# A change to a kernel

A Trainium2 kernel in Tile. Each change is traced through the code before it is run; then its result is given, and at the end why.

## The inputs

The reference program's inputs, by name, type and shape:

~~~text
x: float32 [6250, 256]
src: int32 [100000]
dst: int32 [100000]
edge_weight: float32 [100000]
L0_mix_Wqkv: float32 [768, 256]
L0_mix_bqkv: float32 [768]
L0_mix_Wproj: float32 [256, 256]
L0_mix_bproj: float32 [256]
L0_mix_temperature: float32 [1, 8, 1, 1]
L0_ffn_gate_w: float32 [256, 16]
L0_ffn_gate_b: float32 [16]
L0_ffn_w1: float32 [16, 256, 512]
L0_ffn_b1: float32 [16, 512]
L0_ffn_w2: float32 [16, 512, 256]
L0_ffn_b2: float32 [16, 256]
L0_ffn_gamma: float32 [256]
L0_ffn_beta: float32 [256]
~~~

## The kernel

This version passes the check below. Parts that the changes do not touch are left out, as marked.

~~~python
from contextlib import ExitStack
import concourse.bass as bass
import concourse.tile as tile
from concourse import mybir
from concourse.bass import ds
from concourse.masks import make_identity
from concourse._compat import with_exitstack
F32 = mybir.dt.float32
BF16 = mybir.dt.bfloat16
I32 = mybir.dt.int32
U32 = mybir.dt.uint32
AF = mybir.ActivationFunctionType
ALU = mybir.AluOpType
AX = mybir.AxisListType
PSUM = bass.MemoryType.PSUM
DRAM = bass.MemoryType.DRAM
P = 128
LN_EPS = 1e-5
NORM_EPS = 1e-12
GRP = 4
# ... lines 21 to 26 left out
def gps_kernel(ctx: ExitStack, tc: tile.TileContext, x, src, dst, ew, wqkvT, bqkv, wprojT, bproj,
               temp, gate_w, gate_b, wpack, b2, gamma, beta, out):
    nc = tc.nc
    N, C = x.shape
    H = temp.shape[1]
    D = C // H
    NE = gate_w.shape[1]
    ROW = wpack.shape[1]
    KC = C // P
    FF = next(f for f in range(P, 8192, P) if KC * f + (f // P) * C + f // P == ROW)
    NF = FF // P
    EP, EC = src.shape
    NT = (N + P - 1) // P
    CHM = n_chunks(2 * N, NE)
    SCALE = float(D) ** 0.25
    ND = D // 2 + 1
    NQ = ND * D
    FW = NQ + D + 1
    HH = P // D
    NF2 = H // HH
    FPC = P // D
    NJ = (ND - 1) // FPC
    MAIN = (ND - 1) * D
    TAIL = FW - MAIN
    KG0 = NF2 * TAIL
    HD = D // 2
    assert MAIN == 512 and NJ * FPC == ND - 1 and KG0 + NF2 * (P + 1) <= 512
    NS = EC // COLS
    HC = COLS // 2
    LIST = (SUB + 1) * P
    BROW = LIST + RUN
    NROW = 2 * NT * BROW + P * RUN
    assert EC == NS * COLS and NT <= 64 and EP < P and EP > 96 and N < 2 ** 13
    assert C == KC * P and HH * D == P and NF2 == KC and GRP * P == 512
    def rows_of(t):
        return min(P, N - t * P)
    groups = [list(range(g, min(g + GRP, NT))) for g in range(0, NT, GRP)]
    def rows_dma(eng, dram, sb, g, store):
        full = [t for t in g if rows_of(t) == P]
        if full:
            d = dram[full[0] * P:(full[-1] + 1) * P, :].rearrange("(t p) c -> p t c", p=P)
            s = sb[:, :len(full), :]
            eng.dma_start(d, s) if store else eng.dma_start(s, d)
        for t in g:
            r = rows_of(t)
            if r < P:
                d, s = dram[t * P:t * P + r, :], sb[:r, t - g[0], :]
                eng.dma_start(d, s) if store else eng.dma_start(s, d)
    const = ctx.enter_context(tc.tile_pool(name="const", bufs=1))
    dram = ctx.enter_context(tc.tile_pool(name="dram", bufs=1, space=DRAM))
    big = ctx.enter_context(tc.tile_pool(name="big", bufs=1))
# ... lines 78 to 85 stand in the diff
    acc = big.tile([P, NT, C], F32, name="acc")
    def early(o, dtype=F32):
        return acc.rearrange("p t c -> p (t c)")[:, o * EC:(o + 1) * EC].bitcast(dtype)
    srci, dstl, ewf, tmpi, lanf, dstf = (early(i, t) for i, t in enumerate((I32, I32, F32, I32, F32, F32)))
    nc.sync.dma_start(srci[:EP], src)
    nc.scalar.dma_start(dstl[:EP], dst)
    nc.scalar.dma_start(ewf[:EP], ew)
    ident = const.tile([P, P], F32, name="ident")
    make_identity(nc, ident)
    ones = const.tile([P, P], F32, name="ones")
    nc.vector.memset(ones, 1.0)
    before = const.tile([P, P], F32, name="before")
    nc.gpsimd.affine_select(out=before, in_=ones, pattern=[[1, P]], base=0, channel_multiplier=-1,
                            compare_op=ALU.is_gt, fill=0.0)
    iota = const.tile([P, P], F32, name="iota")
    nc.gpsimd.iota(iota, pattern=[[1, P]], base=0, channel_multiplier=0,
                   allow_small_or_imprecise_dtypes=True)
    pidx = const.tile([P, 1], F32, name="pidx")
    nc.gpsimd.iota(pidx, pattern=[[0, 1]], base=0, channel_multiplier=1,
                   allow_small_or_imprecise_dtypes=True)
    zeros = const.tile([P, 512], F32, name="zeros")
    nc.vector.memset(zeros, 0.0)
    wq = acc[:, NT - 2 * 3:, :].rearrange("p t c -> p (t c)").rearrange("p (k f) -> p k f", k=KC)
    bq = acc[:, NT - 3 * 3:NT - 2 * 3, :].rearrange("p t c -> p (t c)")
    nc.sync.dma_start(wq, wqkvT.rearrange("(k p) f -> p k f", p=P))
    wp = const.tile([P, KC, C], F32, name="wp")
    nc.sync.dma_start(wp, wprojT.rearrange("(k p) f -> p k f", p=P))
    gw = const.tile([P, KC, NE], F32, name="gw")
    nc.sync.dma_start(gw, gate_w.rearrange("(k p) f -> p k f", p=P))
    def row_bcast(v, n, name, t=None):
        if t is None:
            t = const.tile([P, n], F32, name=name)
        nc.sync.dma_start(t, bass.AP(tensor=v.tensor, offset=v.offset, ap=[[0, P], [1, n]]))
        return t
    row_bcast(bqkv, 3 * C, "bq", bq)
    bp = row_bcast(bproj, C, "bp")
    gb = row_bcast(gate_b, NE, "gb")
    gam = row_bcast(gamma, C, "gam")
    bet = row_bcast(beta, C, "bet")
    fac = const.tile([P, 2, H], F32, name="fac")
    nc.sync.dma_start(fac[:, 0], bass.AP(tensor=temp.tensor, offset=temp.offset, ap=[[0, P], [1, H]]))
    nc.vector.tensor_scalar(fac[:, 0], fac[:, 0], SCALE, None, op0=ALU.mult)
    nc.vector.memset(fac[:, 1], SCALE)
    eps = const.tile([P, 2, H], F32, name="eps")
    nc.vector.memset(eps[:, 0], NORM_EPS / SCALE)
    nc.vector.memset(eps[:, 1], NORM_EPS)
    NTE = NT + (-NT) % GRP
# ... lines 133 to 140 stand in the diff
    widx = const.tile([P, CHM], I32, name="widx")
    gidx = const.tile([P, CHM], I32, name="gidx")
    sidx = const.tile([P, CHM], I32, name="sidx")
    jidx = const.tile([P, CHL * WBUF], F32, name="jidx")
    nc.gpsimd.iota(jidx, pattern=[[1, CHL * WBUF]], base=0, channel_multiplier=0,
                   allow_small_or_imprecise_dtypes=True)
    jlane = const.tile([P, CHL, WBUF], F32, name="jlane")
    nc.gpsimd.iota(jlane, pattern=[[1, CHL], [0, WBUF]], base=0, channel_multiplier=0,
                   allow_small_or_imprecise_dtypes=True)
    pone = const.tile([P, 1], F32, name="pone")
    nc.vector.tensor_scalar(pone, pidx, 1.0, None, op0=ALU.add)
    cone = const.tile([P, 2 * NT], F32, name="cone")
    nc.gpsimd.iota(cone, pattern=[[1, 2 * NT]], base=1, channel_multiplier=0,
                   allow_small_or_imprecise_dtypes=True)
    assert P <= 256 and 2 * NT <= 256
# ... lines 156 to 162 stand in the diff
    onesb = const.tile([P, P], BF16, name="onesb")
    nc.vector.memset(onesb, 1.0)
    ctr = const.tile([P, D + D], F32, name="ctr")
    nc.vector.tensor_add(ctr[:, :D], ident[:, 0:D], ident[:, D:2 * D])
    nc.vector.tensor_add(ctr[:, :D], ctr[:, :D], ident[:, 2 * D:3 * D])
    nc.vector.tensor_add(ctr[:, :D], ctr[:, :D], ident[:, 3 * D:4 * D])
    nc.vector.tensor_copy(ctr[:, D:], ctr[:, :D])
    pair = const.tile([P, ND - 1, D], F32, name="pair")
    c0 = ctr[:, :]
    nc.vector.tensor_tensor(
        pair, bass.AP(tensor=c0.tensor, offset=c0.offset, ap=[c0.ap[0], [0, ND - 1], [1, D]]),
        bass.AP(tensor=c0.tensor, offset=c0.offset, ap=[c0.ap[0], [1, ND - 1], [1, D]]), op=ALU.add)
    nc.vector.tensor_copy(pair[:, 0, :], ctr[:, :D])
    pairf = pair.rearrange("p d i -> p (d i)")
    idv = ident.rearrange("p (h c) -> p h c", c=D)
    half = const.tile([P, HH, HD], F32, name="half")
    nc.vector.tensor_add(half, idv[:, :, :HD], idv[:, :, HD:])
    headof = const.tile([P, HH], F32, name="headof")
    nc.vector.tensor_reduce(headof, idv, AX.X, ALU.add)
    headof2 = const.tile([P, HH], F32, name="headof2")
    nc.vector.tensor_reduce(headof2, ident.rearrange("p (a h c) -> p h a c", h=HH, c=HD), AX.XY, ALU.add)
    blk1 = const.tile([P, HH, D], F32, name="blk1")
    nc.vector.tensor_copy(blk1, headof[:, :, None].to_broadcast([P, HH, D]))
    s4 = const.tile([P, 1], F32, name="s4")
    nc.vector.memset(s4, SCALE ** 4)
    qT = [hold[:, GRP * g:GRP * (g + 1), :].rearrange("p t c -> p (t c)")
          .rearrange("p (k n) -> p k n", k=KC) for g in range(len(groups))]
    wsq = const.tile([P, NF2, NJ, P], F32, name="wsq")
    wtl = const.tile([NF2 * HH * HD, NF2, P], F32, name="wtl")
    wlin = const.tile([P, NF2, P], F32, name="wlin")
    wden = const.tile([P, NF2, P], F32, name="wden")
    wcol = const.tile([P, 2, NF2], F32, name="wcol")
    def stats(mv, i, src_ap, r, pool):
        st = pool.tile([P, 6], F32, name="bst", bufs=3)
        nc.vector.bn_stats(st[:r], src_ap)
# ... lines 198 to 207 left out
        o = once[:r, h0:h0 + HH, :]
        nc.vector.tensor_tensor(
            bass.AP(tensor=f.tensor, offset=f.offset,
                    ap=[[f.ap[0][0], r], [FW, HH], [D, ND], [1, D]]),
            bass.AP(tensor=o.tensor, offset=o.offset,
                    ap=[o.ap[0], [o.ap[1][0], HH], [0, ND], [1, D]]),
            bass.AP(tensor=e.tensor, offset=e.offset,
                    ap=[e.ap[0], [e.ap[1][0], HH], [1, ND], [1, D]]),
            op=ALU.mult)
        nc.scalar.copy(f[:r, :, NQ:NQ + D], e[:, :, 0:D])
    nodes = ctx.enter_context(ExitStack())
    edge = nodes.enter_context(tc.tile_pool(name="edge", bufs=1))
    pgn = nodes.enter_context(tc.tile_pool(name="pgnn", bufs=1, space=PSUM))
    dsti = edge.tile([P, NT, SUB], I32, name="dsti")
    lane = edge.tile([P, NT, SUB], F32, name="lane")
    wedge = edge.tile([P, NT, SUB], F32, name="wedge")
    okf = edge.tile([P, 1], F32, name="okf")
    flag = edge.tile([1, 2], I32, name="flag")
    per = 2 * NROW // P
    assert NROW * 2 == per * P
    for e in es_d:
        v = e.rearrange("(p n) -> p n", p=P)
        for o in range(0, per, 2048):
            n = min(2048, per - o)
            z = bass.AP(tensor=zeros.tensor, offset=zeros.offset,
                        ap=[zeros.ap[0], [0, n // 512], [1, 512]]) if n % 512 == 0 else None
            if z is not None:
                nc.gpsimd.dma_start(v[:, o:o + n].rearrange("p (a b) -> p a b", b=512), z)
            else:
                for q in range(o, o + n, 512):
                    m = min(512, o + n - q)
                    nc.gpsimd.dma_start(v[:, q:q + m], zeros[:, :m])
    srt = ExitStack()
    sp = srt.enter_context(tc.tile_pool(name="sort", bufs=1))
# ... lines 242 to 252 stand in the diff
    nc.vector.tensor_copy(binf[:EP], tmpi[:EP])
    nc.vector.tensor_scalar(tmpi[:EP], srci[:EP], P - 1, None, op0=ALU.bitwise_and)
    nc.vector.tensor_copy(lanf[:EP], tmpi[:EP])
    nc.vector.tensor_copy(dstf[:EP], dstl[:EP])
    nc.vector.scalar_tensor_tensor(rec[:EP, :, 0], dstf[:EP], float(P), lanf[:EP], op0=ALU.mult,
                                   op1=ALU.add)
    nc.scalar.copy(rec[:EP, :, 1], ewf[:EP])
    rank = sp.tile([P, EC], F32, name="rank")
    pick = sp.tile([P, NS + 1], BF16, name="pick")
    isrow = sp.tile([P, 1], F32, name="isrow")
    nc.vector.tensor_scalar(isrow, pidx, float(EP), None, op0=ALU.is_equal)
    nc.vector.tensor_copy(pick, isrow.to_broadcast([P, NS + 1]))
    live = sp.tile([P, 1], F32, name="live")
    base = sp.tile([P, 1], F32, name="base")
    upper = sp.tile([P, 1], F32, name="upper")
    spare = sp.tile([P, 1], F32, name="spare")
    nc.vector.tensor_scalar(upper, pidx, 64.0, None, op0=ALU.is_ge)
    nc.vector.scalar_tensor_tensor(spare, upper, -64.0, pidx, op0=ALU.mult, op1=ALU.add)
    nc.vector.tensor_scalar(live, spare, float(NT), None, op0=ALU.is_lt)
    nc.vector.scalar_tensor_tensor(base, upper, float(NT), spare, op0=ALU.mult, op1=ALU.add)
    nc.vector.tensor_scalar(base, base, float(BROW), None, op0=ALU.mult)
    nc.vector.tensor_scalar(spare, pidx, float(RUN), float(2 * NT * BROW), op0=ALU.mult, op1=ALU.add)
    nc.vector.tensor_sub(base, base, spare)
    nc.vector.tensor_mul(base, base, live)
    nc.vector.tensor_add(base, base, spare)
    nc.vector.tensor_scalar(base, base, 2.0, None, op0=ALU.mult)
    nc.vector.tensor_scalar(live, live, -2.0, None, op0=ALU.mult)
    nc.vector.scalar_tensor_tensor(base, live, -float(LIST), base, op0=ALU.mult, op1=ALU.add)
    room = sp.tile([P, 1], F32, name="room")
    nc.vector.memset(room, float(LIST))
    OHB = 5
    ohs, ohfs, crows = [], [], []
    for i in range(OHB):
        ohs.append(sp.tile([P, COLS * NT + 16], BF16, name=f"oh{i}"))
# ... lines 287 to 291 left out
    nc.tensor.matmul(cum, ones, zeros, start=True, stop=False, skip_group_check=True)
    rks, crs, ros, runs, idxs = {}, {}, {}, {}, {}
    def hot(s):
        oh = ohs[s % OHB]
        nc.vector.tensor_tensor(
            oh[:EP, :COLS * NT].rearrange("p (c b) -> p c b", b=NT),
            iota[:EP, None, :NT].to_broadcast([EP, COLS, NT]),
# ... lines 299 to 317 left out
    def place(s):
        rk, oh = rks.pop(s), ohs[s % OHB]
# ... lines 320 to 325 left out
        nc.vector.tensor_tensor(ohr[:EP], iota[:EP, None, :RUN].to_broadcast([EP, COLS, RUN]),
# ... lines 327 to 332 left out
    def collect(s):
        cr, ohf = crs.pop(s), ohfs[s % OHB]
# ... lines 335 to 342 left out
    def evict(s):
        run = sp.tile([P, 2 * RUN], F32, name="run", bufs=4)
        nc.scalar.copy(run, ros.pop(s))
        idx = sp.tile([P, 1], I32, name="idx", bufs=4)
        left = sp.tile([P, 1], F32, name="left", bufs=4)
        nc.scalar.activation(left, cum[:, s:s + 1], AF.Relu, scale=-1.0, bias=room)
        nc.scalar.activation(idx, left, AF.Identity, scale=live, bias=base)
        runs[s], idxs[s] = run, idx
    def scatter(s):
        e = es_d[s % 2]
        nc.gpsimd.indirect_dma_start(
            out=e.rearrange("(n k) -> n k", k=2 * RUN),
            out_offset=bass.IndirectOffsetOnAxis(ap=idxs.pop(s), axis=1), in_=runs.pop(s), in_offset=None)
    lns = {}
    def norm_load(g):
        xg = sp.tile([P, GRP, C], F32, name="xl", bufs=3)
        rows_dma(nc.sync, x, xg, g, False)
        mv = sp.tile([P, GRP, 2], F32, name="mvl", bufs=3)
        if rows_of(g[-1]) < P:
            nc.vector.memset(mv, 1.0)
        lns[g[0]] = xg, mv
    def norm_stats(t):
        xg, mv = lns[t - t % GRP]
        stats(mv, t % GRP, xg[:rows_of(t), t % GRP, :], rows_of(t), sp)
    def norm_out(g):
        xg, mv = lns.pop(g[0])
        n = len(g)
        rows_dma(nc.sync, xb_d, xg, g, True)
        std = sp.tile([P, GRP], F32, name="std", bufs=2)
# ... lines 372 to 375 left out
        nc.vector.reciprocal(std[:, :n], std[:, :n])
        nb = sp.tile([P, GRP], F32, name="nb", bufs=2)
        nc.vector.scalar_tensor_tensor(nb[:, :n], mv[:, :n, 0], -1.0, std[:, :n], op0=ALU.mult,
                                       op1=ALU.mult)
        xo = sp.tile([P, GRP, C], F32, name="xo", bufs=2)
        for i, t in enumerate(g):
            yield
            r = rows_of(t)
            nc.scalar.activation(xo[:r, i, :], xg[:r, i, :], AF.Identity, scale=std[:r, i:i + 1],
# ... lines 385 to 387 left out
    def piece():
        while pieces:
# ... lines 390 to 392 left out
            except StopIteration:
                pieces.pop(0)
    with tc.manual_schedule():
        norm_load(groups[0])
        for s in range(NS + 5):
# ... lines 398 to 412 left out
            if s % 2 == 0 and s // 2 < NT:
                t = s // 2
                if t % GRP == 0 and t // GRP + 1 < len(groups):
                    norm_load(groups[t // GRP + 1])
                norm_stats(t)
                if t == groups[t // GRP][-1]:
                    pieces.append(norm_out(groups[t // GRP]))
# ... lines 420 to 436 left out
    def unpack(b0, n):
# ... lines 438 to 448 left out
        both = gp.tile([P, 7, SUB], I32, name="both", bufs=2)
        nc.vector.tensor_copy(both[:, :n], r[:, :, :, 0])
        nc.vector.tensor_scalar(dsti[:, s, :], both[:, :n], 7, None, op0=ALU.logical_shift_right)
        nc.vector.tensor_scalar(both[:, :n], both[:, :n], P - 1, None, op0=ALU.bitwise_and)
# ... lines 453 to 458 left out
    def fetch(j):
        b, o = divmod(j, SUB)
        m = gp.tile([P, C], F32, name="msg", bufs=10)
        nc.gpsimd.indirect_dma_start(
            out=m, out_offset=None, in_=xn_d,
            in_offset=bass.IndirectOffsetOnAxis(ap=dsti[:, b, o:o + 1], axis=0))
        s = gp.tile([P, P], F32, name="sel", bufs=10)
        nc.vector.tensor_scalar(s, iota, lane[:, b, o:o + 1], wedge[:, b, o:o + 1], op0=ALU.is_equal,
                                op1=ALU.mult)
        msgs[j] = m, s
    def seg(n, ahead=8):
        state["owed"] += n
        while state["owed"] > 0:
# ... lines 472 to 475 left out
            while state["f"] < min(j + ahead + 1, CHE):
                f = state["f"]
                if f % SUB == 0 and batches and batches[0][0] <= f // SUB + 2:
                    unpack(*batches.pop(0))
                fetch(f)
                state["f"] += 1
            m, s = msgs.pop(j)
# ... lines 483 to 487 left out
            if o == SUB - 1:
                r = rows_of(b)
                nc.scalar.copy(acc[:r, b, :], state["ps"][:r])
# ... lines 491 to 497 left out
    for b in range(NF2 + 1):
        nc.tensor.matmul(gram[:, b, :], ones, zeros[:, :512], start=True, stop=False,
# ... lines 500 to 507 left out
    def qkv_load(g):
        xa = work.tile([P, GRP, C], F32, name="xa", bufs=2)
        rows_dma(nc.sync, xn_d, xa, g, False)
        xas[g[0]] = xa
    def turn_x(t):
        r, i = rows_of(t), t % GRP
        if i == 0 and t + GRP < NT:
            qkv_load(groups[t // GRP + 1])
        xTs[t] = transposed(work, pgw, xas[t - i][:r, i, :], r, "xT", "tp")
    def qkv(t):
        r, xT = rows_of(t), xTs.pop(t)
# ... lines 519 to 525 left out
    def biased(t):
        r, o = rows_of(t), qkvs.pop(t)
# ... lines 528 to 533 left out
    def norms(t):
        r, sq = rows_of(t), nrms[t]
# ... lines 536 to 538 left out
    def scaled(t):
        r, nrm, qk = rows_of(t), nrms.pop(t), qks.pop(t)
        nc.vector.tensor_tensor(nrm[:r], nrm[:r], eps[:r].rearrange("p a h -> p (a h)"), op=ALU.max)
        nc.vector.reciprocal(nrm[:r], nrm[:r])
        nc.vector.tensor_mul(nrm[:r], nrm[:r], fac[:r].rearrange("p a h -> p (a h)"))
        ext = work.tile([P, H, D + D // 2], F32, name="ext")
        nc.vector.tensor_mul(ext[:r, :, :D], qk[:r, H:, :], nrm[:r, H:, None].to_broadcast([r, H, D]))
        once = pgw.tile([P, H, D], F32, name="once")
        nc.scalar.copy(once[:r], ext[:r, :, :D])
        nc.scalar.copy(ext[:r, :, D:], ext[:r, :, :D // 2])
        exts[t] = ext, once
        nc.scalar.copy(kns[t % 2][:r, :, :P].rearrange("p f (h d) -> p f h d", d=D),
                       ext[:r, :, :D].rearrange("p (f h) d -> p f h d", f=NF2))
        qn = qns[t] = work.tile([P, H, D], F32, name="qn")
        nc.vector.tensor_mul(qn[:r], qk[:r, :H, :], nrm[:r, :H, None].to_broadcast([r, H, D]))
    def turn_q(t):
        r, gi, i, qn = rows_of(t), t // GRP, t % GRP, qns.pop(t)
# ... lines 556 to 560 left out
    def products(t, hf):
        features(fts[hf], exts[t][1], exts[t][0], hf * HH, rows_of(t))
    def totals(t, hf):
        r, last, vt, f = rows_of(t), t == NT - 1, vts[t], fts[hf]
# ... lines 565 to 573 left out
    def gram_tile(t):
# ... lines 575 to 588 left out
        if t + 1 < NT:
            scaled(t + 1)
# ... lines 591 to 594 left out
    with tc.manual_schedule():
        qkv_load(groups[0])
# ... lines 597 to 602 left out
        scaled(0)
        turn_q(0)
        for t in range(NT):
            if t % 3 == 1 and t // 3 < NE:
                e = t // 3
                nc.sync.dma_start(wp_d[e * P:(e + 1) * P, :ROW], wpack[e * P:(e + 1) * P, :])
                nc.sync.dma_start(wp_d[e * P:(e + 1) * P, ROW:],
# ... lines 610 to 614 left out
    with tc.If(fv > 0):
        with tc.tile_pool(name="all", bufs=1) as ap_, tc.tile_pool(name="all_p", bufs=1, space=PSUM) as app:
            s0 = ap_.tile([P, EC], I32, name="s0")
            d0 = ap_.tile([P, EC], I32, name="d0")
# ... lines 619 to 626 left out
            icol = ap_.tile([P, COLS], I32, name="icol")
            with tc.For_i(0, NT, 1) as fb:
                nc.sync.dma_start(fsum, xb_d[ds(fb * P, P), :])
                with tc.For_i(0, EC, COLS) as fc:
# ... lines 631 to 634 left out
                    for k in range(COLS):
                        fm = ap_.tile([P, C], F32, name="fm", bufs=2)
                        nc.gpsimd.indirect_dma_start(
                            out=fm[:EP], out_offset=None, in_=xn_d,
                            in_offset=bass.IndirectOffsetOnAxis(ap=icol[:EP, k:k + 1], axis=0))
                        fs = ap_.tile([P, P], F32, name="fs", bufs=2)
                        nc.vector.tensor_scalar(fs[:EP], iota[:EP], fcol[:EP, 0, k:k + 1],
# ... lines 642 to 648 left out
    with tc.If(lv > 0):
        with tc.tile_pool(name="last", bufs=1) as lp_, tc.tile_pool(name="last_p", bufs=1, space=PSUM) as lpp_:
            with tc.For_i(0, NT, 1) as fb:
# ... lines 652 to 654 left out
                for i, e in enumerate(es_d):
# ... lines 656 to 661 left out
                li = lp_.tile([P, 3], I32, name="li")
                nc.vector.tensor_copy(li[:, 0:1], lr[:, 0:1])
                nc.vector.tensor_scalar(li[:, 1:2], li[:, 0:1], 7, None, op0=ALU.logical_shift_right)
                nc.vector.tensor_scalar(li[:, 2:3], li[:, 0:1], P - 1, None, op0=ALU.bitwise_and)
# ... lines 666 to 669 left out
                nc.gpsimd.indirect_dma_start(
                    out=lm, out_offset=None, in_=xn_d,
                    in_offset=bass.IndirectOffsetOnAxis(ap=li[:, 1:2], axis=0))
                ls_ = lp_.tile([P, P], F32, name="ls_")
                nc.vector.tensor_scalar(ls_, iota, lf[:, 0:1], lf[:, 1:2], op0=ALU.is_equal, op1=ALU.mult)
# ... lines 675 to 683 left out
    with tc.tile_pool(name="pw", bufs=2, space=PSUM) as pw:
# ... lines 685 to 738 left out
    def base_load(gi):
        if gi < len(groups):
            xg = work.tile([P, GRP, C], F32, name="xg", bufs=2)
            g = groups[gi]
# ... lines 743 to 749 left out
    def start_group(gi):
        g = groups[gi]
        w = sum(rows_of(t) for t in g)
        ps = pb.tile([P, 512], F32, name="fp", bufs=4)
# ... lines 754 to 756 left out
        return dict(gi=gi, g=g, w=w, q=qT[gi], tail=square(ps, w), qf={}, rec={}, y={},
                    oT=work.tile([P, KC, 512], F32, name="oT"))
    def sums_of(G, hf, j):
        w, out = G["w"], []
        for h in range(HH):
            ps = pb.tile([P, 512], F32, name="fp", bufs=4)
# ... lines 763 to 789 left out
    def inverse(G, hf):
# ... lines 791 to 796 left out
        for c in range(0, w, P):
            nc.vector.reciprocal(t[:, c:min(c + P, w)], t[:, c:min(c + P, w)])
    def project(G, i):
        t = G["g"][i]
        r, xg = rows_of(t), xbs[G["gi"]]
# ... lines 802 to 808 left out
        if i == 0:
            G["mv"] = work.tile([P, GRP, 2], F32, name="mv")
            if rows_of(G["g"][-1]) < P:
                nc.vector.memset(G["mv"], 1.0)
        nc.vector.tensor_add(hold[:r, t, :], hold[:r, t, :], acc[:r, t, :])
# ... lines 814 to 816 left out
    def los(t, n):
        t0 = groups[-1][0]
        rows = acc[:, t:t + n, :] if t < t0 else lolast[:, t - t0:t - t0 + n, :]
        return rows.rearrange("p t c -> p (t c)").bitcast(BF16).rearrange("p (c f l) -> p c f l", f=2, l=P)
    due = []
    def split():
        if not due:
            return
        g, rank_, m = due.pop(0)
        ri = work.tile([P, 2, 2 * GRP], I32, name="ri", bufs=1)
# ... lines 827 to 829 left out
        nc.vector.tensor_scalar(ri[:, 1, :m], ri[:, 0, :m], P - 1, None, op0=ALU.bitwise_and)
        lf = work.tile([P, 2 * GRP], F32, name="lf", bufs=1)
        nc.vector.tensor_copy(lf[:, :m], ri[:, 1, :m])
        o = los(g[0], len(g))
        nc.vector.tensor_tensor(o[:, :, 0, :], iota[:, None, :].to_broadcast([P, m, P]),
                                lf[:, :m, None].to_broadcast([P, m, P]), op=ALU.is_equal)
        nc.vector.tensor_tensor(o[:, :, 1, :], o[:, :, 0, :],
                                cone[:, 2 * g[0]:2 * g[0] + m, None].to_broadcast([P, m, P]), op=ALU.mult)
        nc.vector.tensor_scalar(o[:, :, 0, :], o[:, :, 0, :], pone, None, op0=ALU.mult)
    def gate(G):
        g, n, mv = G["g"], len(G["g"]), G["mv"]
        rstd = work.tile([P, GRP], F32, name="rstd")
        nc.vector.tensor_scalar(rstd[:, :n], mv[:, :n, 1], LN_EPS, None, op0=ALU.add)
        nc.scalar.activation(rstd[:, :n], rstd[:, :n], AF.Sqrt)
        yield
        nc.vector.reciprocal(rstd[:, :n], rstd[:, :n])
        nb = work.tile([P, GRP], F32, name="nb")
        nc.vector.scalar_tensor_tensor(nb[:, :n], mv[:, :n, 0], -1.0, rstd[:, :n], op0=ALU.mult,
                                       op1=ALU.mult)
        i8 = work.tile([P, GRP, 8], U32, name="i8")
        def normed(i):
            r, t = rows_of(g[i]), g[i]
            nc.scalar.activation(acc[:r, t, :], hold[:r, t, :], AF.Identity, scale=rstd[:r, i:i + 1],
                                 bias=nb[:r, i:i + 1])
        yield
        normed(0)
        for i, t in enumerate(g):
            r = rows_of(t)
            yield
            tp = pb.tile([P, KC, P], F32, name="tp", tag="gt")
            for k in range(KC):
                nc.tensor.transpose(tp[:, k, :r], acc[:r, t, k * P:(k + 1) * P], ident[:r, :r])
            xT = work.tile([P, KC, P], F32, name="xT", bufs=1)
            nc.scalar.copy(xT[:, :, :r], tp[:, :, :r])
            if i + 1 < n:
                normed(i + 1)
# ... lines 866 to 875 stand in the diff
                nc.tensor.matmul(lg[:r], xT[:, k, :r], gw[:, k, :], start=k == 0, stop=k == KC - 1)
            ls = work.tile([P, NE], F32, name="ls")
            nc.vector.tensor_add(ls[:r], lg[:r], gb[:r])
# ... lines 879 to 885 stand in the diff
            if a < b:
                r = rows_of(g[b - 1])
                nc.vector.tensor_copy(i2[:r, a:b, :], i8[:r, a:b, 0:2])
                nc.vector.tensor_tensor(
                    ohall[:r, g[a]:g[b - 1] + 1, :, :],
                    iota[:r, None, None, :NE].to_broadcast([r, b - a, 2, NE]),
                    i2[:r, a:b, :, None].to_broadcast([r, b - a, 2, NE]), op=ALU.is_equal)
        yield
        rk = pb.tile([P, 2 * GRP + 1, NE], F32, name="rk", tag="gt")
        oh = ohall.rearrange("p t k e -> p (t k) e")[:, 2 * g[0]:, :]
        m = 2 * n
        nc.tensor.matmul(rk[:, :m + 1, :], beforeb, oh[:, 0:m + 1, :], start=True, stop=False,
                         skip_group_check=True)
        for k in range(1, m + 1):
            nc.tensor.matmul(rk[:, k:m + 1, :], onesb, oh[:, 0:m + 1 - k, :], start=False, stop=k == m,
                             skip_group_check=True)
        rt = work.tile([P, 2 * GRP + 1, NE], F32, name="rt", bufs=1)
        yield
        tot = const.tile([P, NE], F32, name=f"tot{len(tots)}")
        nc.vector.tensor_tensor(rt[:, :m + 1, :], rk[:, :m + 1, :],
                                tots[-1][:, None, :].to_broadcast([P, m + 1, NE]), op=ALU.add)
        nc.vector.tensor_copy(tot, rt[:, m, :])
        tots.append(tot)
        nc.vector.tensor_tensor(rt[:, :m, :], rt[:, :m, :], oh[:, :m, :], op=ALU.mult)
        rank_ = rankm[:, g[0]:g[-1] + 1, :].rearrange("p t k -> p (t k)")
        nc.vector.tensor_reduce(rank_, rt[:, :m, :], AX.X, ALU.add)
        due.append((g, rank_, m))
    gates = []
    def tick():
        while gates:
            try:
                next(gates[0])
                return True
            except StopIteration:
                gates.pop(0)
        return False
    with tc.manual_schedule():
        base_load(0)
        prev = last = None
        for gi in range(len(groups)):
            G = start_group(gi)
            for hf in range(NF2):
                for j in range(NJ):
# ... lines 929 to 938 left out
                    if prev and 0 <= i < len(prev["g"]):
                        project(prev, i)
                        if i == len(prev["g"]) - 1:
                            gates.append(gate(prev))
                            xbs.pop(prev["gi"])
# ... lines 944 to 963 left out
    wts = [wtp.tile([P, WROW], F32, name=f"wt{b}") for b in range(WBUF)]
    def weights(j):
        nc.gpsimd.indirect_dma_start(
            out=wts[j % WBUF], out_offset=None, in_=wp_d,
            in_offset=bass.IndirectOffsetOnAxis(ap=widx[:, j:j + 1], axis=0),
            bounds_check=NE * P - 1, oob_is_err=False)
    with tc.tile_pool(name="list", bufs=1) as lp, tc.tile_pool(name="list_p", bufs=1, space=PSUM) as lpp, \
            tc.manual_schedule():
        nci = lp.tile([P, NE], I32, name="nci")
        nc.vector.tensor_scalar(nci, tots[-1], float(P - 1), None, op0=ALU.add)
        nc.vector.tensor_scalar(nci, nci, 7, None, op0=ALU.logical_shift_right)
        nchunk = lp.tile([P, NE], F32, name="nchunk")
        nc.vector.tensor_copy(nchunk, nci)
        cend = lp.tile([P, NE], F32, name="cend")
        nc.vector.tensor_tensor_scan(cend, nchunk, zeros[:, :NE], 0.0, op0=ALU.add, op1=ALU.add)
        base = lp.tile([P, NE], F32, name="base")
        nc.vector.tensor_sub(base, cend, nchunk)
        baseb = lp.tile([P, NE], BF16, name="baseb")
        nc.vector.tensor_scalar(baseb, base, 2.0, None, op0=ALU.add)
        ob = lp.tile([P, NTP, NE], BF16, name="ob")
        nc.vector.tensor_tensor(ob, ohall[:, :NT].rearrange("p t k e -> p (t k) e"),
                                baseb[:, None, :].to_broadcast([P, NTP, NE]), op=ALU.mult)
        hif = lp.tile([P, NTP], F32, name="hif")
        nc.vector.tensor_reduce(hif, ob, AX.X, ALU.add)
        nc.vector.scalar_tensor_tensor(hif, hif, -2.0, rankhi, op0=ALU.add, op1=ALU.add)
        held = lp.tile([P, CHL * WBUF], F32, name="held")
        nc.vector.tensor_scalar(held, jidx, cend[:, NE - 1:NE], None, op0=ALU.is_lt)
        lanes = lp.tile([P, 3, WBUF], F32, name="lanes")
        nc.vector.tensor_reduce(lanes[:, 0], held.rearrange("p (i l) -> p l i", l=WBUF), AX.X, ALU.add)
        nc.vector.tensor_tensor_scan(lanes[:, 1], lanes[:, 0], zeros[:, :WBUF], 0.0, op0=ALU.add, op1=ALU.add)
        nc.vector.tensor_sub(lanes[:, 2], lanes[:, 1], lanes[:, 0])
        cidx = lp.tile([P, CHL, WBUF], F32, name="cidx")
        nc.vector.tensor_tensor(cidx, jlane, lanes[:, 2][:, None, :].to_broadcast([P, CHL, WBUF]), op=ALU.add)
        cidx = cidx.rearrange("p i l -> p (i l)")
        full = lp.tile([P, CHL * WBUF], F32, name="full")
        nc.vector.scalar_tensor_tensor(full, cidx, 1.0, held, op0=ALU.add, op1=ALU.mult)
        nc.vector.tensor_scalar(full, full, -1.0, None, op0=ALU.add)
        pls = [lpp.tile([P, CHM], F32, name=f"pl{i}") for i in range(2)]
        BAT = 14
        for c0 in range(0, NTP, BAT):
            w = min(BAT, NTP - c0)
            hi1 = lp.tile([P, BAT, CHM], BF16, name="hi1", bufs=2)
            nc.vector.tensor_tensor(hi1[:, :w], full[:, None, :CHM].to_broadcast([P, w, CHM]),
                                    hif[:, c0:c0 + w, None].to_broadcast([P, w, CHM]), op=ALU.is_equal)
            for c in range(c0, c0 + w):
                o = los(c // 2, 1)[:, c % 2]
                for i in range(2):
                    nc.tensor.matmul(pls[i], o[:, i, :], hi1[:, c - c0, :], start=c == 0, stop=c == NTP - 1)
            if c0 == 0:
                ends = lp.tile([P, NE + 1], F32, name="ends")
                nc.vector.tensor_mul(ends[:NE, :NE], cend[:NE], ident[:NE, :NE])
                nc.vector.tensor_reduce(ends[:NE, NE:], ends[:NE, :NE], AX.X, ALU.add)
                ge = lp.tile([P, CHM], F32, name="ge")
                nc.vector.tensor_scalar(ge[:NE], cidx[:NE, :CHM], ends[:NE, NE:], None, op0=ALU.is_ge)
                pe = lpp.tile([P, CHM], F32, name="pe")
                nc.tensor.matmul(pe, ones[:NE, :], ge[:NE], start=True, stop=True)
                ef = lp.tile([P, CHM], F32, name="ef")
                nc.vector.tensor_scalar(ef, pe, float(NE - 1), float(P), op0=ALU.min, op1=ALU.mult)
                nc.vector.tensor_scalar(widx, ef, pidx, None, op0=ALU.add)
                same = lp.tile([P, CHM], F32, name="same")
                nc.vector.tensor_tensor(same[:, WBUF:], ef[:, WBUF:], ef[:, :CHM - WBUF], op=ALU.is_equal)
                nc.vector.scalar_tensor_tensor(same[:, WBUF:], same[:, WBUF:], float(NE * P), ef[:, WBUF:],
                                               op0=ALU.mult, op1=ALU.add)
                nc.vector.tensor_scalar(widx[:, WBUF:], same[:, WBUF:], pidx, None, op0=ALU.add)
                for j in range(WBUF - 1):
                    weights(j)
        ent = lp.tile([P, 2, CHM], F32, name="ent")
# ... lines 1031 to 1040 stand in the diff
        B1 = W2 + NF * C
# ... lines 1042 to 1048 stand in the diff
        def turn(j, k):
            if k == 0:
                xTs[j] = pm.tile([P, KC, P], F32, name="tp"), mp.tile([P, KC, P], F32, name="xcT")
            ps, t = xTs[j]
            nc.tensor.transpose(ps[:, k, :], xcs[j][:, k * P:(k + 1) * P], ident)
            if k == KC - 1:
                nc.scalar.copy(t, ps)
        def hidden(j, f):
            wt, xT = wts[j % WBUF], xTs[j][1]
            if f == 0:
                hTs[j] = mp.tile([P, NF, P], F32, name="hT", bufs=2)
            ph = pm.tile([P, P], F32, name="ph", bufs=4)
            for k in range(KC):
                nc.tensor.matmul(ph, wt[:, k * FF + f * P:k * FF + (f + 1) * P], xT[:, k, :], start=k == 0,
                                 stop=k == KC - 1)
            nc.scalar.activation(hTs[j][:, f, :], ph, AF.Relu, bias=wt[:, B1 + f:B1 + f + 1])
# ... lines 1065 to 1091 stand in the diff
                    hidden(j, f)
                if j + 1 < CHM and f < KC:
                    turn(j + 1, f)
                lag, part = divmod(f + NF // 2, NF)
                if 0 <= j - 1 + lag < CHM:
                    result(j - 1 + lag, part)
                if f == 0 and j + AHEAD < CHM:
                    tokens(j + AHEAD)
                if f == NF // 2 - 1:
                    if j + WBUF - 1 < CHM:
                        weights(j + WBUF - 1)
                    if j:
                        back(j - 1)
            if j % 2 == 0 and j // 2 < NT:
                r, t = rows_of(j // 2), j // 2
# ... lines 1107 to 1139 stand in the diff
            rstd = fp.tile([P, GRP], F32, name="rstd", bufs=3)
            nc.vector.tensor_scalar(rstd[:, :n], mv[:, :n, 1], LN_EPS, None, op0=ALU.add)
            nc.scalar.activation(rstd[:, :n], rstd[:, :n], AF.Sqrt)
            outs[gi] = z, mv, rstd
        def normed(gi):
            g, (z, mv, rstd) = groups[gi], outs[gi]
            n = len(g)
            nc.vector.reciprocal(rstd[:, :n], rstd[:, :n])
            nb = fp.tile([P, GRP], F32, name="nb", bufs=3)
            nc.vector.scalar_tensor_tensor(nb[:, :n], mv[:, :n, 0], -1.0, rstd[:, :n], op0=ALU.mult,
                                           op1=ALU.mult)
            for i, t in enumerate(g):
                r = rows_of(t)
                nc.scalar.activation(z[:r, i, :], z[:r, i, :], AF.Identity, scale=rstd[:r, i:i + 1],
                                     bias=nb[:r, i:i + 1])
                nc.gpsimd.tensor_tensor(z[:r, i, :], z[:r, i, :], gam[:r], op=ALU.mult)
        def finish(gi):
            g, z = groups[gi], outs.pop(gi)[0]
            n, r = len(g), rows_of(g[-1])
            for a, b, r in [(0, n, P)] if r == P else [(0, n - 1, P), (n - 1, n, r)]:
# ... lines 1160 to 1179 stand in the diff
def kernel(x, src, dst, edge_weight, L0_mix_Wqkv, L0_mix_bqkv, L0_mix_Wproj, L0_mix_bproj,
           L0_mix_temperature, L0_ffn_gate_w, L0_ffn_gate_b, L0_ffn_w1, L0_ffn_b1, L0_ffn_w2,
           L0_ffn_b2, L0_ffn_gamma, L0_ffn_beta):
    import numpy as np
    import concourse.bacc as bacc
    from concourse.bass_utils import run_bass_kernel_spmd
    a = {k: np.asarray(v) for k, v in dict(
        x=x, src=src, dst=dst, ew=edge_weight, wqkv=L0_mix_Wqkv, bqkv=L0_mix_bqkv,
        wproj=L0_mix_Wproj, bproj=L0_mix_bproj, temp=L0_mix_temperature, gate_w=L0_ffn_gate_w,
        gate_b=L0_ffn_gate_b, w1=L0_ffn_w1, b1=L0_ffn_b1, w2=L0_ffn_w2, b2=L0_ffn_b2,
        gamma=L0_ffn_gamma, beta=L0_ffn_beta).items()}
    e, c, f = a["w1"].shape
    es = _edge_shape(a["src"].size)
    wpack = np.concatenate([
        a["w1"].reshape(e, c // P, P, f).transpose(0, 2, 1, 3).reshape(e * P, -1),
        a["w2"].reshape(e, f // P, P, c).transpose(0, 2, 1, 3).reshape(e * P, -1),
        a["b1"].reshape(e, f // P, P).transpose(0, 2, 1).reshape(e * P, -1)], axis=1)
    ins = [
        ("x", a["x"]), ("src", a["src"].reshape(es)), ("dst", a["dst"].reshape(es)),
        ("ew", a["ew"].reshape(es)), ("wqkvT", a["wqkv"].T), ("bqkv", a["bqkv"][None]),
        ("wprojT", a["wproj"].T), ("bproj", a["bproj"][None]), ("temp", a["temp"].reshape(1, -1)),
        ("gate_w", a["gate_w"]), ("gate_b", a["gate_b"][None]), ("wpack", wpack), ("b2", a["b2"]),
        ("gamma", a["gamma"][None]), ("beta", a["beta"][None])]
    nc = bacc.Bacc("TRN2", target_bir_lowering=False, num_devices=1)
    arrays, args = {}, []
    for name, v in ins:
        v = np.ascontiguousarray(v)
        arrays[f"in_{name}"] = v
        args.append(nc.dram_tensor(f"in_{name}", v.shape, mybir.dt.from_np(v.dtype),
                                   kind="ExternalInput").ap())
    args.append(nc.dram_tensor("out_0", a["x"].shape, F32, kind="ExternalOutput").ap())
    with tile.TileContext(nc) as tc:
        gps_kernel(tc, *args)
    r = run_bass_kernel_spmd(nc, [arrays], core_ids=[0])
    return r.results[0]["out_0"]
~~~

## The check

Each version is built for the chip and then run in the instruction-level simulator with its race detector on. The run must end, and the outputs must be finite and agree with the reference within bounds. A version can fail by a data race, a semaphore race, a deadlock, NaN or inf, wrong values, a read of memory that it has not written, or a refusal by the build. The simulator fills memory that was never written with NaN and refuses most reads of bytes that still belong to an earlier tile. Tile gives a tile its slot at its first write; tiles of one tag take their slots in the order in which the code first writes them, while other ready work may be reordered; a deadlock over slots is found when the kernel is built.

## Change 1, to the kernel above

~~~diff
--- before.py
+++ after.py
@@ -78,8 +78,9 @@
     xn_d = dram.tile([N, C], F32, name="xn_d")
     xb_d = dram.tile([NT * P, C], F32, name="xb_d")
     es_d = [dram.tile([2 * NROW], F32, name=f"es{i}_d") for i in range(2)]
-    ln_d = dram.tile([1 + NT * P, C], F32, name="ln_d")
-    ys_d = dram.tile([1 + 2 * NT * P + P, C], F32, name="ys_d")
+    LROW = C + 4
+    ln_d = dram.tile([1 + NT * P, LROW], F32, name="ln_d")
+    ys_d = dram.tile([1 + NT * P + P, C], F32, name="ys_d")
     WROW = ROW + C
     wp_d = dram.tile([NE * P, WROW], F32, name="wp_d")
     hold = big.tile([P, GRP * len(groups), C], F32, name="hold")
@@ -133,8 +134,8 @@
     ohall = const.tile([P, NTE, 2, NE], BF16, name="ohall")
     nc.gpsimd.memset(ohall, 0.0)
     rankm = const.tile([P, NT, 2], F32, name="rankm")
-    top = const.tile([P, NT, 2], F32, name="top")
-    nc.vector.memset(top, 0.0)
+    gap = const.tile([P, NT], F32, name="gap")
+    odd = const.tile([P, CHM], F32, name="odd")
     WBUF = 6
     CHL = (CHM + WBUF - 1) // WBUF
     assert WBUF < CHM <= 512
@@ -156,7 +157,7 @@
     rankhi = const.tile([P, 2 * NT], F32, name="rankhi")
     lolast = const.tile([P, len(groups[-1]), C], F32, name="lolast")
     spill = const.tile([P, 1], F32, name="spill")
-    nc.gpsimd.iota(spill, pattern=[[0, 1]], base=1 + 2 * NT * P, channel_multiplier=1,
+    nc.gpsimd.iota(spill, pattern=[[0, 1]], base=1 + NT * P, channel_multiplier=1,
                    allow_small_or_imprecise_dtypes=True)
     beforeb = const.tile([P, P], BF16, name="beforeb")
     nc.vector.tensor_copy(beforeb, before)
@@ -242,11 +243,12 @@
     spp = srt.enter_context(tc.tile_pool(name="sort_p", bufs=1, space=PSUM))
     if rows_of(NT - 1) < P:
         nc.sync.dma_start(xb_d[N:NT * P, :], zeros[:NT * P - N, :C])
-    nc.sync.dma_start(ln_d[0:1, :], zeros[:1, :C])
+    nc.sync.dma_start(ln_d[0:1, :], zeros[:1, :LROW])
+    nc.sync.dma_start(ys_d[1 + NT * P:, :], zeros[:, :C])
     if rows_of(NT - 1) < P:
         r0 = rows_of(NT - 1)
         nc.sync.dma_start(ln_d[1:, :].rearrange("(p t) c -> p t c", t=NT)[r0:, NT - 1, :],
-                          zeros[:P - r0, :C])
+                          zeros[:P - r0, :LROW])
     binf = sp.tile([P, EC], F32, name="binf")
     rec = sp.tile([P, EC, 2], F32, name="rec")
     nc.vector.tensor_scalar(tmpi[:EP], srci[:EP], 7, None, op0=ALU.logical_shift_right)
@@ -866,10 +868,12 @@
             if i == 0:
                 split()
             if i == n - 1:
-                rows = ln_d[1:, :].rearrange("(p t) c -> p t c", t=NT)
-                for p0, p1, a, b in [(0, P, 0, n)] if r == P else [(0, P, 0, n - 1), (0, r, n - 1, n)]:
-                    if a < b:
-                        nc.sync.dma_start(rows[p0:p1, g[a]:g[b - 1] + 1, :], acc[p0:p1, g[a]:g[b - 1] + 1, :])
+                for d in (ln_d, ys_d):
+                    rows = d[1:1 + NT * P, :].rearrange("(p t) c -> p t c", t=NT)
+                    for p0, p1, a, b in [(0, P, 0, n)] if r == P else [(0, P, 0, n - 1), (0, r, n - 1, n)]:
+                        if a < b:
+                            nc.sync.dma_start(rows[p0:p1, g[a]:g[b - 1] + 1, :C],
+                                              acc[p0:p1, g[a]:g[b - 1] + 1, :])
             yield
             lg = pb.tile([P, NE], F32, name="lg", tag="gt")
             for k in range(KC):
@@ -879,7 +883,11 @@
             m8 = work.tile([P, 8], F32, name="m8")
             nc.vector.max(m8[:r], ls[:r])
             nc.vector.max_index(i8[:r, i, :], m8[:r], ls[:r])
-            nc.vector.tensor_copy(top[:r, t, :], m8[:r, 0:2])
+            nc.vector.tensor_sub(gap[:r, t:t + 1], m8[:r, 1:2], m8[:r, 0:1])
+        gaps = ln_d[1:1 + NT * P, :].rearrange("(p t) c -> p t c", t=NT)
+        for p1, a, b in [(P, 0, n)] if r == P else [(P, 0, n - 1), (r, n - 1, n)]:
+            if a < b:
+                nc.sync.dma_start(gaps[:p1, g[a]:g[b - 1] + 1, C:C + 1], gap[:p1, g[a]:g[b - 1] + 1, None])
         yield
         i2 = work.tile([P, GRP, 2], F32, name="i2")
         for a, b in [(0, n)] if rows_of(g[-1]) == P else [(0, n - 1), (n - 1, n)]:
@@ -1031,10 +1039,14 @@
         nc.vector.tensor_scalar(ent[:, 0], pls[0], float(2 * NT), -float(2 * NT), op0=ALU.mult, op1=ALU.add)
         nc.vector.tensor_tensor(ent[:, 1], pls[1], ent[:, 0], op=ALU.add)
         nc.vector.tensor_scalar(gidx, ent[:, 1], 0.0, 1.0, op0=ALU.max, op1=ALU.add)
+        even = lp.tile([P, CHM], I32, name="even")
+        nc.vector.tensor_scalar(even, gidx, 1, None, op0=ALU.bitwise_and)
         nc.vector.tensor_scalar(gidx, gidx, 1, None, op0=ALU.logical_shift_right)
         none = lp.tile([P, CHM], F32, name="none")
         nc.vector.tensor_scalar(none, ent[:, 1], 0.0, spill, op0=ALU.is_lt, op1=ALU.mult)
-        nc.vector.scalar_tensor_tensor(sidx, ent[:, 1], 0.0, none, op0=ALU.max, op1=ALU.add)
+        nc.vector.tensor_copy(ent[:, 0], gidx)
+        nc.vector.tensor_tensor(sidx, ent[:, 0], none, op=ALU.add)
+        nc.vector.tensor_copy(odd, even)
     with tc.tile_pool(name="moe", bufs=3) as mp, tc.tile_pool(name="pm", bufs=2, space=PSUM) as pm, \
             tc.manual_schedule():
         W2 = KC * FF
@@ -1042,7 +1054,7 @@
         xcs, xTs, hTs, ycs = {}, {}, {}, {}
         AHEAD = 8
         def tokens(j):
-            xcs[j] = mp.tile([P, C], F32, name="xc", bufs=AHEAD + 4)
+            xcs[j] = mp.tile([P, LROW], F32, name="xc", bufs=AHEAD + 3)
             nc.gpsimd.indirect_dma_start(
                 out=xcs[j], out_offset=None, in_=ln_d,
                 in_offset=bass.IndirectOffsetOnAxis(ap=gidx[:, j:j + 1], axis=0))
@@ -1065,27 +1077,30 @@
         def result(j, f):
             wt, hT = wts[j % WBUF], hTs[j]
             if f == 0:
-                ycs[j] = pm.tile([P, C], F32, name="py"), mp.tile([P, C], F32, name="yc", bufs=4)
-                nc.vector.tensor_add(xcs[j], xcs[j], wt[:, ROW:])
-            py, yc = ycs[j]
+                yc = mp.tile([P, C], F32, name="yc", bufs=3)
+                sh = mp.tile([P, 4], F32, name="sh", bufs=2)
+                d = xcs.pop(j)[:, C:C + 1]
+                nc.scalar.activation(sh[:, 0:1], d, AF.Exp)
+                nc.scalar.activation(sh[:, 1:2], d, AF.Exp, scale=odd[:, j:j + 1])
+                nc.vector.tensor_scalar(sh[:, 2:3], sh[:, 0:1], 1.0, None, op0=ALU.add)
+                nc.vector.reciprocal(sh[:, 2:3], sh[:, 2:3])
+                nc.vector.tensor_mul(sh[:, 3:4], sh[:, 2:3], sh[:, 1:2])
+                nc.vector.tensor_scalar(yc, wt[:, ROW:], sh[:, 3:4], None, op0=ALU.mult)
+                ycs[j] = pm.tile([P, C], F32, name="py"), yc, sh
+            py, yc, sh = ycs[j]
             nc.tensor.matmul(py, hT[:, f, :], wt[:, W2 + f * C:W2 + (f + 1) * C], start=f == 0,
                              stop=f == NF - 1)
             if f == NF - 1:
-                nc.vector.tensor_add(yc, py, xcs.pop(j))
+                nc.vector.scalar_tensor_tensor(yc, py, sh[:, 3:4], yc, op0=ALU.mult, op1=ALU.add)
                 xTs.pop(j), hTs.pop(j)
         def back(j):
             nc.gpsimd.indirect_dma_start(
                 out=ys_d, out_offset=bass.IndirectOffsetOnAxis(ap=sidx[:, j:j + 1], axis=0),
-                in_=ycs.pop(j)[1], in_offset=None)
+                in_=ycs.pop(j)[1], in_offset=None, compute_op=ALU.add)
         for j in range(AHEAD):
             tokens(j)
         for k in range(KC):
             turn(0, k)
-        nc.vector.tensor_sub(top[:, :, 1], top[:, :, 1], top[:, :, 0])
-        nc.scalar.activation(top[:, :, 1], top[:, :, 1], AF.Exp)
-        nc.vector.tensor_scalar(top[:, :, 0], top[:, :, 1], 1.0, None, op0=ALU.add)
-        nc.vector.reciprocal(top[:, :, 0], top[:, :, 0])
-        nc.vector.tensor_mul(top[:, :, 1], top[:, :, 1], top[:, :, 0])
         for j in range(CHM + 1):
             for f in range(NF):
                 if j < CHM:
@@ -1107,33 +1122,25 @@
                 nc.vector.tensor_add(hold[:r, t, :], hold[:r, t, :], bet[:r])
     wtx.close()
     with tc.tile_pool(name="fin", bufs=2) as fp, tc.manual_schedule():
-        ys = ys_d[1:1 + 2 * NT * P, :].rearrange("(p t k) c -> p t k c", t=NT, k=2)
+        ys = ys_d[1:1 + NT * P, :].rearrange("(p t) c -> p t c", t=NT)
         loads, outs = {}, {}
         def load(gi):
             g = groups[gi]
-            y = loads[gi] = fp.tile([P, GRP, 2, C], F32, name="y2", bufs=4)
+            y = loads[gi] = fp.tile([P, GRP, C], F32, name="y2", bufs=8)
             for i, t in enumerate(g):
                 if rows_of(t) < P:
                     nc.sync.dma_start(y[:rows_of(t), i], ys[:rows_of(t), t])
             full = [t for t in g if rows_of(t) == P]
             if full:
                 nc.sync.dma_start(y[:, :len(full)], ys[:, full[0]:full[-1] + 1])
-        def scaled(gi):
-            y = loads[gi]
-            for i, t in enumerate(groups[gi]):
-                r = rows_of(t)
-                nc.scalar.mul(y[:r, i, 0, :], y[:r, i, 0, :], top[:r, t, 0:1])
         def combine(gi):
-            g, y = groups[gi], loads.pop(gi)
+            g, z = groups[gi], loads.pop(gi)
             n = len(g)
-            z = fp.tile([P, GRP, C], F32, name="z", bufs=6)
             mv = fp.tile([P, GRP, 2], F32, name="mv", bufs=3)
             if rows_of(g[-1]) < P:
                 nc.vector.memset(mv, 1.0)
             for i, t in enumerate(g):
                 r = rows_of(t)
-                nc.vector.scalar_tensor_tensor(z[:r, i, :], y[:r, i, 1, :], top[:r, t, 1:2], y[:r, i, 0, :],
-                                               op0=ALU.mult, op1=ALU.add)
                 stats(mv, i, z[:r, i, :], r, fp)
                 if i == 0 and gi - 1 in outs:
                     normed(gi - 1)
@@ -1160,20 +1167,17 @@
                 if a < b:
                     nc.vector.tensor_add(z[:r, a:b, :], z[:r, a:b, :], hold[:r, g[a]:g[b - 1] + 1, :])
             rows_dma(nc.sync, out, z, g, True)
-        for gi in range(3):
+        for gi in range(5):
             load(gi)
-        scaled(0)
         for gi in range(len(groups) + 2):
-            if gi + 1 < len(groups):
-                scaled(gi + 1)
             if gi < len(groups):
                 combine(gi)
-                if gi + 3 < len(groups):
-                    load(gi + 3)
             elif gi - 1 in outs and gi == len(groups):
                 normed(gi - 1)
             if gi >= 2:
                 finish(gi - 2)
+            if gi + 5 < len(groups):
+                load(gi + 5)
 def _edge_shape(n):
     p = next(p for p in range(P, 0, -1) if n % p == 0)
     return p, n // p
~~~

### Trace

1. Hunks in order.
 - DRAM tiles: `ln_d` widens from C to `LROW = C + 4` columns; `ys_d` shrinks to `1 + NT*P + P` rows.
 - Const: `top` goes; `gap` [P, NT] and `odd` [P, CHM] come, neither with a memset.
 - `spill` base becomes `1 + NT*P`.
 - Zero fills: `ln_d` row 0 and its pad rows at LROW width; `ys_d` rows from `1 + NT*P`.
 - `gate`: the row store goes to both `ln_d[..., :C]` and `ys_d`; `gap` is stored to column C of `ln_d`.
 - List stage: `even`, `odd`, and a new `sidx`.
 - Moe: `xc` is [P, LROW] with 11 bufs; `result` weights by a share; tag `sh` is new; `yc` has 3 bufs; `back` scatters with `compute_op=ALU.add`; the `top` softmax is removed.
 - Final stage: `scaled` and `z` removed, `y2` halves with 8 bufs, five loads ahead.

2. Sizes. `MAIN == 512` with `(ND-1)*D`, and `ctr` adding four blocks of D, fit D=32, HH=4, ND=17, FW=577, TAIL=65. The assert `KG0 + NF2*(P+1) <= 512` gives 194*NF2 <= 512, so KC=NF2 is at most 2 and C at most 256. LROW is at most 260, so `zeros[:1, :LROW]` fits in 512 columns. `ys_d[1 + NT*P:, :]` is 128 rows by C, matching `zeros[:, :C]`. Those shapes agree.

3. Do the indices still name the right rows? `cone` is one-based and `pone` is p+1, so a filled entry is ent = p*2NT + c + 1. For ent=1, `gidx` is 2, `even` is 0, and the shift gives row 1. For ent=2: 3, 1, row 1. For ent=3: 4, 0, row 2. For ent=2*NT*P the row is NT*P, the last row of `ln_d`. An empty entry is negative: the max gives 0, plus 1 is 1, `even` is 1, row 0, and `none` adds `1 + NT*P + p`, one spill row per partition, the last being NT*P+P, inside the tile. `ent[:, 0]` is overwritten only after `ent[:, 1]` has been formed from it, and `none` reads `ent[:, 1]`. `even` is int32 from int32, a bitwise op as elsewhere in the code, and `odd` is fully written by `tensor_copy(odd, even)` before moe.

4. Is the share right? `gap` is m8[1]-m8[0]. `sh[:,0]` is exp(d); `sh[:,1]` is exp(d*odd), 1 for the first expert and exp(d) for the second. Dividing by 1+exp(d) gives the two softmax shares. `yc` becomes share*b2 + share*py, and `ys_d` already holds the normed row. The shares sum to 1, so the old result of row plus weighted expert outputs is reproduced. `odd` as a [P,1] scale is a legal pointer operand, and py is the sole PSUM tensor input of the last op.

5. Can the additions into `ys_d` lose updates? The Trainium skill's DMA page says an accumulate reads its destination and writes later, so another access to those bytes must wait on its semaphore, and that indices within one DMA must be unique. A chunk belongs to one expert and a token's two experts differ, so each index is unique there; spill rows differ by p. Across chunks, `back(j-1)` and `back(j)` both write the tile `ys_d` through unknown indices. Tile tracks write-after-write on a tile and generates the semaphores, so each scatter waits for the earlier one, and for the zero fill and the row stores. The later load of `ys` is ordered by read-after-write. This closes by that tracking.

6. Slots. `tokens(j+8)` at f=0 of trip j takes the slot of chunk j-3; with 11 bufs. Chunk j-3 is last read at `result(j-3, 0)`, in trip j-3 at f=NF//2, earlier in code. `turn(j, k)` reads `xcs[j]` during trip j-1, before the pop. `yc` of chunk j is first written in trip j and scattered in trip j+1 at f=NF//2-1, right after `result(j, NF-1)` in that same f; chunk j+3 takes the slot later. `sh` has 2 bufs and lives from trip j to mid trip j+1, so chunk j+2 follows its release. The first trip has only `tokens(0..7)` outstanding, and at j=CHM the tail of `result(CHM-1)` and `back(CHM-1)`. No cycle over slots appears. In the final stage, 5 loads ahead plus groups gi-2 to gi make 8 at most, and `finish(gi-2)` precedes `load(gi+5)`, which reuses the slot of gi-3.

7. The `gap` store: column C, four bytes per descriptor, from `gap[:p1, g[a]:..., None]`. Each of those cells is written by `tensor_sub(gap[:r, t:t + 1], ...)` in the same group before. The partial last tile is split by r. Slow by the DMA page, but bytes are right. Whether the builder objects to 4-byte runs is not stated.

8. Who writes every byte that `tokens` reads? The gather is `out=xcs[j]` [P, LROW] with `in_=ln_d`, so it moves whole rows of C+4 columns. Writers of `ln_d`: row 0 at LROW width; pad rows of the last tile at LROW width; token rows through `rows[..., :C]`; and column C through `gaps[..., C:C + 1]`. For a real token row, for example row 1, columns C+1, C+2 and C+3 have no writer anywhere in the printed lines.

9. Could an unseen line fill them? `ln_d` is named in printed hunks at every point where the old code wrote it, and an unchanged unseen line would be written for width C. So token rows carry three never-written floats, NaN by the simulator's fill. `tokens(0)` gathers them for every filled lane.

10. Does anything consume them? `turn` reads `k*P:(k+1)*P` up to C, and `d` reads column C. No compute touches C+1..C+3, so outputs do not become NaN from them. The violation is the DMA read itself. The check counts a read of memory the version has not written as a failure, and the gather is such a read on every schedule. The fills at LROW width in row 0 and the pad rows cover those columns only there.

11. Weighing. The index algebra, share algebra, slots and accumulate ordering hold. The certain fault on every schedule is the gather of three unwritten columns of each real `ln_d` row, met at the first `tokens`. The remaining doubt is whether the simulator checks a DMA source whose bytes nobody later uses. The forecast is a refusal as a read of unwritten memory; a pass is possible if plain copies are not checked.

Verdict before the run: it reads memory that it has not written, or goes out of bounds (chance of passing: 40 in 100).

### Result

The version produced NaN or inf.

~~~text
NonfiniteError: ln_d_67 has 384 nan elements, 1.153846153846154% of the runs that the gather moves
~~~

## Trying a fix

Step 8 found this. In `ln_d_67`, 384 is 128 rows times 3, and 1.153846% makes the gather 33280 elements, 128 rows of 260. No reader needs columns C+1 to C+3, so `LROW = C + 1` removes them at their source.

~~~diff
--- before.py
+++ after.py
@@ -79,5 +79,5 @@
     xb_d = dram.tile([NT * P, C], F32, name="xb_d")
     es_d = [dram.tile([2 * NROW], F32, name=f"es{i}_d") for i in range(2)]
-    LROW = C + 4
+    LROW = C + 1
     ln_d = dram.tile([1 + NT * P, LROW], F32, name="ln_d")
     ys_d = dram.tile([1 + NT * P + P, C], F32, name="ys_d")
~~~

With C = 256 each gathered row has 257 elements: the row store writes 256 and the `gap` store writes the last, while row 0 and the pad rows are zeroed at full width. Every tile shrinks, so slots and space keep fitting. The remaining risk is what the first gather hid: the accumulating scatters into `ys_d`, their ordering and the share arithmetic, none of which the failed run reached. They read as sound, so a pass is likelier than not. Chance of passing: 82 in 100.

The patched version passed the check.

The run confirms that `LROW = C + 1` removes the unwritten bytes. The scatters and shares also pass the check; the patched version was not run on a chip. The patch cures the fault and gives up only three unused columns. A zero fill of columns C+1 to C+3 is another possible place, untested. The forecast's "Every tile shrinks" is false: of the tiles, only `ln_d` and the `xc` tiles, whose widths use `LROW`, shrink.

## Why change 1 failed

The rule that decides is the checker's, as the message shows: a gather must not move unwritten bytes, whether or not a later instruction uses them. Before the change `ln_d` was C wide, and the stores of C columns filled each gathered token row completely.

On a chip these three columns would be stale bytes that the code never uses: `turn` reads below C and `result` reads column C. Only the checker objects; no chip run was made.

The trace in hindsight. Steps 8 and 9 decided it, and they hold. Step 11's predicted class, "a refusal as a read of unwritten memory", came out as non-finite data found at the gather. Step 10 is right that nothing computes on those columns.

One count is false. Step 6 says "The first trip has only `tokens(0..7)` outstanding"; at f=0 of trip 0, `tokens(j + AHEAD)` also issues `tokens(8)` when 8 < CHM. Eleven bufs still suffice.

Step 9 rested in part on left-out lines. Step 11's doubt, whether a DMA source nobody uses is checked, is settled for an indirect gather: it is; the message says nothing of plain copies. The patched version keeps the accumulating scatter of step 5 and the 4-byte `gap` store of step 7, and the check accepted both.

To carry over. When a DRAM row is widened to carry an extra field and then gathered whole, count the columns that each store fills against the new width, padding included, even where no compute reads the padding.
